# Initial row-major state rebuilt on the tensor engine through the spare PSUM bank, with a new split of turns, fills and weight preparation over the steps

A Trainium2 kernel in raw Bass, reviewed for correctness before it was run.

## The reference

~~~python
import numpy as np
import jax
import jax.numpy as jnp
def _softmax(x, axis=-1):
    return jax.nn.softmax(x, axis=axis)
def _gelu(x):
    return jax.nn.gelu(x, approximate=True)
def _silu(x):
    return jax.nn.silu(x)
def _sigmoid(x):
    return jax.nn.sigmoid(x)
def _layernorm(x, axis=-1, eps=1e-05):
    m = jnp.mean(x, axis=axis, keepdims=True)
    v = jnp.var(x, axis=axis, keepdims=True)
    return (x - m) / jnp.sqrt(v + eps)
def _scatter_add(tgt, idx, src, axis=0):
    return tgt.at[idx].add(src)
def _segment_sum(src, seg, n):
    return jax.ops.segment_sum(src, seg, n)
kernel_name = 'mk_rec_standalone_d1_rec_r8_596371'
def setup_inputs(seed: int=0):
    np.random.seed(seed)
    _w = jnp.asarray
    def _rec_inputs():
        import jax
        import jax.numpy as jnp
        _rk = jax.random.key(seed)
        r_state = -0.000928989 + 1.00043 * jax.random.normal(jax.random.fold_in(_rk, 1), (2048, 256), jnp.float32)
        r_token = jax.random.randint(jax.random.fold_in(_rk, 2), (2048,), 49, 31986, jnp.int32)
        return (r_state, r_token)
    r_state, r_token = _rec_inputs()
    def _L0_rec_setup():
        import jax, jax.numpy as jnp
        import numpy as np
        VOCAB = 4000
        HIDDEN = 256
        NLAYERS = 6
        BATCH = 512
        key = jax.random.key(seed)
        k1, k2, k3, k4 = jax.random.split(key, 4)
        state = jax.random.normal(k1, (BATCH, HIDDEN), dtype=jnp.float32)
        token = jax.random.randint(k2, (BATCH,), 0, VOCAB, dtype=jnp.int32)
        ih = jax.random.normal(k3, (NLAYERS, VOCAB, HIDDEN), dtype=jnp.float32) * 0.02
        hh = jax.random.normal(k4, (NLAYERS, HIDDEN, HIDDEN), dtype=jnp.float32) * 0.02
        return {'state': state, 'token': token, 'ih': ih, 'hh': hh}
    _L0_rec_all = _L0_rec_setup()
    _L0_rec_in = {k: v for k, v in _L0_rec_all.items() if k in ('ih', 'hh')}
    del _L0_rec_all
    return {'r_state': r_state, 'r_token': r_token, 'L0_rec_ih': _L0_rec_in['ih'], 'L0_rec_hh': _L0_rec_in['hh']}
def reference(r_state, r_token, L0_rec_ih, L0_rec_hh):
    import jax
    import jax.numpy as jnp
    def _L0_rec_ref(state, token, ih, hh):
        import jax, jax.numpy as jnp
        import numpy as np
        VOCAB = 4000
        HIDDEN = 256
        NLAYERS = 6
        BATCH = 512
        n_layers = ih.shape[0]
        for i in range(n_layers):
            gate = ih[i][token]
            state = jnp.tanh(state + jnp.matmul(state, hh[i]) * gate)
        return state
    y = _L0_rec_ref(r_state, r_token, L0_rec_ih, L0_rec_hh)
    return y
_drawn_inputs = setup_inputs
def setup_inputs(seed=0):
    import zlib
    import numpy as np
    out = dict(_drawn_inputs(seed))
    spreads = {}
    factors = {'L0_rec_ih': 3.854, 'L0_rec_hh': 3.835}
    for name, (base, spread) in spreads.items():
        noise = np.random.default_rng([zlib.crc32(name.encode()), seed]).standard_normal(out[name].shape)
        drawn = base * np.exp(spread * noise) if base else spread * noise
        out[name] = jnp.asarray(drawn.astype(out[name].dtype))
    for name, factor in factors.items():
        out[name] = (out[name] * factor).astype(out[name].dtype)
    return out
~~~

## The kernel before

This version passed the check below.

~~~python
import concourse.bass as bass
from concourse import mybir
from contextlib import ExitStack
def gated_recurrence(nc, token, state_cols, state_rows, weights, gate_rows, out):
    fp32, fp16 = mybir.dt.float32, mybir.dt.float16
    i32, u32 = mybir.dt.int32, mybir.dt.uint32
    ALU = mybir.AluOpType
    ACT = mybir.ActivationFunctionType
    P = 128
    ROWS = token.shape[0]
    LAYERS, _, KC, HID = weights.shape
    VOCAB = gate_rows.shape[0] - (P - 1)
    TILES = ROWS // P
    PAIR = 2
    PAIRS = TILES // PAIR
    LAST = LAYERS - 1
    SPLIT = LAYERS - 1
    order = [(l, q) for l in range(LAYERS) for q in range(PAIRS)]
    at = {lq: i for i, lq in enumerate(order)}
    STEPS = len(order)
    END = STEPS - 1
    DMA_PAIRS = (1, 3, 5, 7)
    LAST_TURN = (LAST - 1, PAIRS - 1)
    TURN_LAG = 3
    HEAD_LAG, HEAD_ROWS_LAG = 3, 1
    REST_LAG, REST_ROWS_LAG = 4, 2
    LAST_ON_DVE = (3, 5, 7)
    WHOLE = 3
    ACT_FILLS = {-1: (4, 7, 10), 1: (12,), 3: (14,)}
    DVE_FILLS = {-1: (3, 5, 6, 8, 9), 0: (11,), 2: (13,), 3: (15,)}
    GROUPS = ((0, 1), (1, SPLIT))
    SUMS_AT = {0: 0, 2: 1, 3: 2, 4: 3, 5: 4}
    TOTALS_AT = {3: 0, 9: 1}
    HEADS_AT = {3: 0, 12: 1, 20: 2, 28: 3, 36: 4}
    RESTS_AT = {4: 0, 13: 1, 21: 2, 29: 3, 37: 4}
    WARM = 9
    TOP = 14
    STATE_SCALE = float(2 ** 15)
    MANTISSA, BIAS = 23, 127
    INDEX_STEPS, SCALE_STEPS = 3, 4
    LOAD_LAG = 3
    PRODUCTS, TURNED, COPIES = 3, 2, 2
    def by_dma(i):
        return order[i][0] < LAST and order[i][1] in DMA_PAIRS and order[i] != LAST_TURN
    def by_pe(i):
        return order[i][0] < LAST and not by_dma(i)
    def on_pool(i):
        layer, q = order[i]
        return layer > 0 and not (layer == LAST and q in LAST_ON_DVE)
    def pe_turns(i):
        return sum(by_pe(n) for n in range(i + 1))
    def dma_turns(i):
        return sum(by_dma(n) for n in range(i + 1))
    def pool_adds(i):
        return sum(on_pool(n) for n in range(i + 1))
    def vector_adds(i):
        return i + 1 - pool_adds(i)
    def landed(l, q):
        return 16 * (l + 1)
    def cuts(i):
        return [slice(j, j + 1) for j in range(PAIR)] if i == END else [slice(0, PAIR)]
    with ExitStack() as ctx:
        def sb(name, shape, dt):
            return ctx.enter_context(nc.sbuf_tensor(name, shape, dt))
        def ps(name, shape, dt):
            return ctx.enter_context(nc.psum_tensor(name, shape, dt))
        def sem(name):
            return ctx.enter_context(nc.semaphore(name))
        state = sb("state", [P, TILES, HID], fp32)
        first_cols = sb("first_cols", [P, PAIRS, KC, PAIR * P], fp32)
        split_cols = sb("split_cols", [P, PAIRS, 2, PAIR, KC, P], fp16)
        split_rows = sb("split_rows", [P, PAIRS, 2, PAIR, HID], fp16)
        gates = sb("gates", [P, TILES, LAYERS, HID], fp32)
        last_row = sb("last_row", [P, LAYERS * HID], fp32)
        sums = sb("sums", [P, PAIRS, PAIR, HID], fp32)
        w_full = sb("w_full", [P, LAYERS, KC * HID], fp32)
        w_head = sb("w_head", [P, SPLIT, KC * HID], fp16)
        w_rest = sb("w_rest", [P, SPLIT, KC * HID], fp16)
        w_abs = sb("w_abs", [P, KC * HID], fp32)
        w_sum = sb("w_sum", [P, SPLIT], fp32)
        w_total = sb("w_total", [P, SPLIT], fp32)
        w_expo = sb("w_expo", [P, SPLIT], i32)
        w_up = sb("w_up", [P, SPLIT], i32)
        w_down = sb("w_down", [P, SPLIT], i32)
        ones = sb("ones", [P, P], fp32)
        ident = sb("ident", [P, P], fp32)
        tok = sb("tok", [P, TILES], i32)
        wrap = sb("wrap", [P, TILES], fp32)
        tok_wrapped = sb("tok_wrapped", [P, TILES], fp32)
        index = sb("index", [P, TILES], u32)
        limit = sb("limit", [P, 1], i32)
        limit_f = sb("limit_f", [P, 1], fp32)
        products = [ps(f"products{n}", [P, PAIR, HID], fp32) for n in range(PRODUCTS)]
        turned = [ps(f"turned{n}", [P, PAIR, KC, P], fp32) for n in range(TURNED)]
        copies = [ps(f"copies{n}", [P, PAIR, HID], fp32) for n in range(COPIES)]
        spare = ps("spare", [P, PAIR, HID], fp32)
        tok_in = sem("tok_in")
        last_in = sem("last_in")
        w_in = [sem(f"w_in{l}") for l in range(LAYERS)]
        cols_in = [sem(f"cols_in{q}") for q in range(PAIRS)]
        rows_in = [sem(f"rows_in{q}") for q in range(PAIRS)]
        gates_in = [sem(f"gates_in{q}") for q in range(PAIRS)]
        act_filled = sem("act_filled")
        vector_filled = sem("vector_filled")
        ident_zero = sem("ident_zero")
        ident_ready = sem("ident_ready")
        limit_ready = sem("limit_ready")
        ones_ready = sem("ones_ready")
        index_steps = sem("index_steps")
        scale_steps = sem("scale_steps")
        w_sum_ready = sem("w_sum_ready")
        total_ready = sem("total_ready")
        w_head_ready = sem("w_head_ready")
        w_rest_ready = sem("w_rest_ready")
        product_ready = sem("product_ready")
        gated_ready = sem("gated_ready")
        vector_added = sem("vector_added")
        pool_added = sem("pool_added")
        state_ready = sem("state_ready")
        turned_ready = sem("turned_ready")
        turned_in = [sem(f"turned_in{q}") for q in range(PAIRS)]
        copy_ready = sem("copy_ready")
        head_ready = sem("head_ready")
        rest_ready = sem("rest_ready")
        head_rows_ready = sem("head_rows_ready")
        rest_rows_ready = sem("rest_rows_ready")
        stored = sem("stored")
        def pair_rows(t, q):
            return t[:, PAIR * q:PAIR * (q + 1), :]
        def product_bank(i, cut):
            return spare if cut.stop - cut.start < PAIR and cut.start > 0 else products[i % PRODUCTS]
        def turned_bank(i):
            return turned[(pe_turns(i) - 1) % TURNED]
        def copy_bank(i):
            return copies[(dma_turns(i) - 1) % COPIES]
        block = ctx.enter_context(nc.Block())
        @block.sync
        def _(sp):
            def load_cols(q):
                sp.dma_start(first_cols[:, q].rearrange("p c r -> p (c r)"),
                             state_cols[q].rearrange("k c r -> k (c r)")).then_inc(cols_in[q], 16)
            def load_rows(q):
                sp.dma_start(pair_rows(state, q), pair_rows(state_rows, q)).then_inc(rows_in[q], 16)
            def load_weights(l):
                sp.dma_start(w_full[:, l], weights[l].rearrange("p c n -> p (c n)")).then_inc(w_in[l], 16)
            sp.dma_start(tok[:, :], token.rearrange("(p t) -> p t", t=TILES)).then_inc(tok_in, 16)
            sp.dma_start(last_row[:, :], gate_rows[VOCAB - 1:]).then_inc(last_in, 16)
            load_cols(0)
            load_weights(0)
            load_cols(1)
            load_rows(0)
            for i in range(STEPS):
                if i + 2 < PAIRS:
                    sp.wait_ge(product_ready, i + 1)
                    load_cols(i + 2)
                    load_rows(i + 1)
                    if i == 0:
                        load_weights(1)
                    elif i <= 2:
                        load_weights(2 * i)
                        load_weights(2 * i + 1)
                elif i + 2 == PAIRS:
                    load_rows(i + 1)
                if i >= LOAD_LAG and by_dma(i - LOAD_LAG):
                    q = order[i - LOAD_LAG][1]
                    sp.wait_ge(rest_rows_ready, dma_turns(i - LOAD_LAG))
                    sp.dma_start_transpose(split_cols[:, q].rearrange("p s j k r -> p (s j k) r"),
                                           split_rows[:, q].rearrange("p s j n -> p (s j n)")).then_inc(turned_in[q], 16)
            out_v = out.rearrange("(p t) h -> p t h", t=TILES)
            stores = 0
            for i in range(STEPS):
                layer, q = order[i]
                if layer == LAST:
                    for n, cut in enumerate(cuts(i)):
                        stores += 1
                        sp.wait_ge(state_ready, i + 1 + n)
                        sp.dma_start(pair_rows(out_v, q)[:, cut], pair_rows(state, q)[:, cut]).then_inc(stored, 16)
            sp.wait_ge(stored, 16 * stores)
        @block.gpsimd
        def _(pool):
            nc.gpsimd.iota(limit[:, :], pattern=[[0, 1]], base=VOCAB - 1, channel_multiplier=1).then_inc(limit_ready, 1)
            nc.gpsimd.memset(ident[:, :], 0.0).then_inc(ident_zero, 1)
            pool.wait_ge(ident_zero, 1)
            nc.gpsimd.affine_select(out=ident[:, :], in_=ident[:, :], compare_op=ALU.not_equal, fill=1.0,
                                    base=0, pattern=[[-1, P]], channel_multiplier=1).then_inc(ident_ready, 1)
            pool.wait_ge(index_steps, INDEX_STEPS)
            by_act = [t for tiles in ACT_FILLS.values() for t in tiles]
            by_vector = [t for tiles in DVE_FILLS.values() for t in tiles]
            for t in range(TILES):
                offset = bass.IndirectOffsetOnAxis(ap=index[:, t:t + 1], axis=0)
                row = gates[:, t].rearrange("p l h -> p (l h)")
                if t < WHOLE:
                    pool.indirect_dma_start(row, None, gate_rows, offset).then_inc(gates_in[t // PAIR], 16)
                    continue
                if t in by_act:
                    pool.wait_ge(act_filled, by_act.index(t) + 1)
                else:
                    pool.wait_ge(vector_filled, by_vector.index(t) + 1)
                pool.indirect_dma_start(row, None, gate_rows, offset, bounds_check=VOCAB - 1,
                                        oob_is_err=False).then_inc(gates_in[t // PAIR], 16)
            for i in range(STEPS):
                if on_pool(i):
                    q = order[i][1]
                    pool.wait_ge(gated_ready, i + 1)
                    nc.gpsimd.tensor_tensor(sums[:, q], sums[:, q], pair_rows(state, q),
                                            ALU.add).then_inc(pool_added, 1)
        @block.tensor
        def _(pe):
            def first_product(q, j, bank):
                for k in range(KC):
                    last = nc.tensor.matmul(bank[:, j, :], first_cols[:, q, k, j * P:(j + 1) * P],
                                            w_full[:, 0, k * HID:(k + 1) * HID],
                                            start=(k == 0), stop=(k == KC - 1))
                return last
            def split_product(l, q, j, bank):
                terms = [(s, w, k) for k in range(KC) for s, w in ((0, w_head), (0, w_rest), (1, w_head))]
                for n, (s, w, k) in enumerate(terms):
                    last = nc.tensor.matmul(bank[:, j, :], split_cols[:, q, s, j, k, :],
                                            w[:, l - 1, k * HID:(k + 1) * HID],
                                            start=(n == 0), stop=(n == len(terms) - 1))
                return last
            def product(i):
                layer, q = order[i]
                if layer == 0:
                    pe.wait_ge(cols_in[q], 16)
                    if i == 0:
                        pe.wait_ge(w_in[0], 16)
                elif by_dma(at[layer - 1, q]):
                    pe.wait_ge(turned_in[q], landed(layer - 1, q))
                else:
                    pe.wait_ge(rest_ready, pe_turns(at[layer - 1, q]))
                if layer > 0 and q == 0:
                    pe.wait_ge(w_rest_ready, layer)
                if i >= PRODUCTS:
                    pe.wait_ge(gated_ready, i + 1 - PRODUCTS)
                for cut in cuts(i):
                    bank = product_bank(i, cut)
                    for j in range(cut.start, cut.stop):
                        last = first_product(q, j, bank) if layer == 0 else split_product(layer, q, j, bank)
                    last.then_inc(product_ready, 1)
            def turn(i):
                q = order[i][1]
                pe.wait_ge(state_ready, i + 1)
                if pe_turns(i) > TURNED:
                    pe.wait_ge(rest_ready, pe_turns(i) - TURNED)
                for j in range(PAIR):
                    for k in range(KC):
                        last = nc.tensor.transpose(turned_bank(i)[:, j, k, :],
                                                   state[:, PAIR * q + j, k * P:(k + 1) * P], ident[:, :])
                last.then_inc(turned_ready, 1)
            def totals(group):
                lo, hi = GROUPS[group]
                pe.wait_ge(w_sum_ready, hi)
                nc.tensor.matmul(spare[:, 0, lo:hi], ones[:, :], w_sum[:, lo:hi],
                                 start=True, stop=True).then_inc(total_ready, 1)
            pe.wait_ge(ones_ready, 1)
            for _ in range(WARM):
                nc.tensor.matmul(spare[:, 0, 0:P], ones[:, :], ones[:, :], start=True, stop=True)
            pe.wait_ge(ident_ready, 1)
            for i in range(STEPS):
                product(i)
                if i in TOTALS_AT:
                    totals(TOTALS_AT[i])
                if i >= TURN_LAG and by_pe(i - TURN_LAG):
                    turn(i - TURN_LAG)
        @block.scalar
        def _(act):
            def fill(t):
                act.wait_ge(last_in, 16)
                nc.scalar.activation(gates[:, t].rearrange("p l h -> p (l h)"), last_row[:, :],
                                     ACT.Copy).then_inc(act_filled, 1)
            def w_sums(l):
                act.wait_ge(w_in[1 + l], 16)
                if l >= 1:
                    act.wait_ge(w_sum_ready, l)
                nc.scalar.activation(w_abs[:, :], w_full[:, 1 + l, :], ACT.Abs,
                                     accum_out=w_sum[:, l:l + 1]).then_inc(w_sum_ready, 1)
            def w_make_head(l):
                act.wait_ge(scale_steps, (1 if l == 0 else 2) * SCALE_STEPS)
                nc.scalar.activation(w_head[:, l, :], w_full[:, 1 + l, :], ACT.Copy,
                                     scale=w_up[:, :].bitcast(fp32)[:, l:l + 1]).then_inc(w_head_ready, 1)
            def make_head(i):
                q = order[i][1]
                act.wait_ge(turned_ready, pe_turns(i))
                nc.scalar.activation(split_cols[:, q, 0], turned_bank(i)[:, :, :, :], ACT.Copy,
                                     scale=STATE_SCALE).then_inc(head_ready, 1)
            def make_head_rows(i):
                q = order[i][1]
                act.wait_ge(copy_ready, dma_turns(i))
                nc.scalar.activation(split_rows[:, q, 0], copy_bank(i)[:, :, :], ACT.Copy,
                                     scale=STATE_SCALE).then_inc(head_rows_ready, 1)
            def new_state(i):
                q = order[i][1]
                if on_pool(i):
                    act.wait_ge(pool_added, pool_adds(i))
                else:
                    act.wait_ge(vector_added, vector_adds(i))
                for n, cut in enumerate(cuts(i)):
                    if n >= 1:
                        act.wait_ge(vector_added, vector_adds(i) + n)
                    nc.scalar.activation(pair_rows(state, q)[:, cut], sums[:, q, cut], ACT.Tanh).then_inc(state_ready, 1)
                if by_dma(i):
                    if dma_turns(i) > COPIES:
                        act.wait_ge(rest_rows_ready, dma_turns(i) - COPIES)
                    nc.scalar.activation(copy_bank(i)[:, :, :], sums[:, q], ACT.Tanh).then_inc(copy_ready, 1)
            for t in ACT_FILLS[-1]:
                fill(t)
            for i in range(STEPS):
                if i >= HEAD_LAG and by_pe(i - HEAD_LAG):
                    make_head(i - HEAD_LAG)
                if i >= HEAD_ROWS_LAG and by_dma(i - HEAD_ROWS_LAG):
                    make_head_rows(i - HEAD_ROWS_LAG)
                new_state(i)
                for t in ACT_FILLS.get(i, ()):
                    fill(t)
                if i in SUMS_AT:
                    w_sums(SUMS_AT[i])
                if i in HEADS_AT:
                    w_make_head(HEADS_AT[i])
        @block.vector
        def _(dve):
            def fill(t):
                dve.wait_ge(last_in, 16)
                nc.vector.tensor_copy(gates[:, t].rearrange("p l h -> p (l h)"),
                                      last_row[:, :]).then_inc(vector_filled, 1)
            def scales(group):
                lo, hi = GROUPS[group]
                done = group * SCALE_STEPS
                dve.wait_ge(total_ready, group + 1)
                nc.vector.tensor_scalar(w_total[:, lo:hi], spare[:, 0, lo:hi], 2.0 ** -90, None,
                                        ALU.max).then_inc(scale_steps, 1)
                dve.wait_ge(scale_steps, done + 1)
                nc.vector.tensor_scalar(w_expo[:, lo:hi], w_total[:, lo:hi].bitcast(i32), 0x7F800000, None,
                                        ALU.bitwise_and).then_inc(scale_steps, 1)
                dve.wait_ge(scale_steps, done + 2)
                nc.vector.tensor_scalar(w_up[:, lo:hi], w_expo[:, lo:hi], -1.0,
                                        float((2 * BIAS + TOP) << MANTISSA),
                                        ALU.mult, ALU.add).then_inc(scale_steps, 1)
                nc.vector.tensor_scalar(w_down[:, lo:hi], w_expo[:, lo:hi], -float((TOP + 15) << MANTISSA), None,
                                        ALU.add).then_inc(scale_steps, 1)
            def w_make_rest(l):
                dve.wait_ge(w_head_ready, l + 1)
                nc.vector.scalar_tensor_tensor(out=w_rest[:, l, :], in0=w_full[:, 1 + l, :],
                                               scalar=w_up[:, :].bitcast(fp32)[:, l:l + 1], in1=w_head[:, l, :],
                                               op0=ALU.mult, op1=ALU.subtract).then_inc(w_rest_ready, 1)
            def gated(i, n, cut):
                layer, q = order[i]
                dve.wait_ge(product_ready, i + 1 + n)
                if layer == 0:
                    dve.wait_ge(gates_in[q], 16 * PAIR)
                product = product_bank(i, cut)[:, cut]
                g = pair_rows(gates, q)[:, cut, layer, :]
                if layer == 0:
                    nc.vector.tensor_tensor(sums[:, q, cut], product, g, ALU.mult).then_inc(gated_ready, 1)
                else:
                    down = w_down[:, :].bitcast(fp32)[:, layer - 1:layer]
                    nc.vector.scalar_tensor_tensor(out=sums[:, q, cut], in0=product, scalar=down, in1=g,
                                                   op0=ALU.mult, op1=ALU.mult).then_inc(gated_ready, 1)
            def add_state(i, n, cut):
                layer, q = order[i]
                dve.wait_ge(gated_ready, i + 1 + n)
                if layer == 0:
                    dve.wait_ge(rows_in[q], 16)
                nc.vector.tensor_tensor(sums[:, q, cut], sums[:, q, cut], pair_rows(state, q)[:, cut],
                                        ALU.add).then_inc(vector_added, 1)
            def make_rest(i):
                q = order[i][1]
                dve.wait_ge(head_ready, pe_turns(i))
                nc.vector.scalar_tensor_tensor(out=split_cols[:, q, 1], in0=turned_bank(i)[:, :, :, :],
                                               scalar=STATE_SCALE, in1=split_cols[:, q, 0], op0=ALU.mult,
                                               op1=ALU.subtract).then_inc(rest_ready, 1)
            def make_rest_rows(i):
                q = order[i][1]
                dve.wait_ge(head_rows_ready, dma_turns(i))
                nc.vector.scalar_tensor_tensor(out=split_rows[:, q, 1], in0=copy_bank(i)[:, :, :], scalar=STATE_SCALE,
                                               in1=split_rows[:, q, 0], op0=ALU.mult,
                                               op1=ALU.subtract).then_inc(rest_rows_ready, 1)
            nc.vector.memset(ones[:, :], 1.0).then_inc(ones_ready, 1)
            dve.wait_ge(limit_ready, 1)
            nc.vector.tensor_copy(limit_f[:, :], limit[:, :]).then_inc(limit_ready, 1)
            dve.wait_ge(tok_in, 16)
            nc.vector.tensor_scalar(wrap[:, :], tok[:, :], 0.0, float(VOCAB), ALU.is_lt,
                                    ALU.mult).then_inc(index_steps, 1)
            dve.wait_ge(index_steps, 1)
            nc.vector.tensor_tensor(tok_wrapped[:, :], tok[:, :], wrap[:, :], ALU.add).then_inc(index_steps, 1)
            dve.wait_ge(index_steps, 2)
            dve.wait_ge(limit_ready, 2)
            nc.vector.tensor_scalar(index[:, :], tok_wrapped[:, :], 0.0, limit_f[:, 0:1], ALU.max,
                                    ALU.min).then_inc(index_steps, 1)
            for t in DVE_FILLS[-1]:
                fill(t)
            for i in range(STEPS):
                for n, cut in enumerate(cuts(i)):
                    gated(i, n, cut)
                    if n == 0 and i >= REST_LAG and by_pe(i - REST_LAG):
                        make_rest(i - REST_LAG)
                    if n == 0 and i >= REST_ROWS_LAG and by_dma(i - REST_ROWS_LAG):
                        make_rest_rows(i - REST_ROWS_LAG)
                    if not on_pool(i):
                        add_state(i, n, cut)
                for t in DVE_FILLS.get(i, ()):
                    fill(t)
                if i in TOTALS_AT:
                    scales(TOTALS_AT[i])
                if i in RESTS_AT:
                    w_make_rest(RESTS_AT[i])
def kernel(**inputs):
    import numpy as _np
    import concourse.bacc as _bacc
    from concourse import mybir as _mybir
    from concourse.bass_utils import run_bass_kernel_spmd as _run
    state = _np.asarray(inputs["r_state"])
    token = _np.asarray(inputs["r_token"])
    ih = _np.asarray(inputs["L0_rec_ih"])
    hh = _np.asarray(inputs["L0_rec_hh"])
    rows, hid = state.shape
    layers, vocab, _ = ih.shape
    tiles, chunks = rows // 128, hid // 128
    gate_rows = ih.transpose(1, 0, 2).reshape(vocab, layers * hid)
    gate_rows = _np.concatenate([gate_rows, _np.repeat(gate_rows[-1:], 127, axis=0)])
    host = {
        "token": token,
        "state_cols": state.reshape(128, tiles // 2, 2, chunks, 128).transpose(1, 4, 3, 2, 0).reshape(
            tiles // 2, 128, chunks, 256),
        "state_rows": state.reshape(128, tiles, hid),
        "weights": hh.reshape(layers, chunks, 128, hid).transpose(0, 2, 1, 3),
        "gate_rows": gate_rows,
    }
    nc = _bacc.Bacc("TRN2", target_bir_lowering=False, num_devices=1)
    arrays, args = {}, []
    for name, a in host.items():
        a = _np.ascontiguousarray(a)
        arrays[f"in_{name}"] = a
        args.append(nc.dram_tensor(f"in_{name}", a.shape, _mybir.dt.from_np(a.dtype), kind="ExternalInput").ap())
    args.append(nc.dram_tensor("out_0", (rows, hid), _mybir.dt.float32, kind="ExternalOutput").ap())
    gated_recurrence(nc, *args)
    r = _run(nc, [arrays], core_ids=[0])
    return r.results[0]["out_0"]
~~~

## The change

The kernel stops loading the initial state twice. It keeps only the column layout in `first_cols`, and the tensor engine transposes each pair into the `spare` bank, where the layer-0 state add reads it directly. The freed load queue prefetches columns three pairs ahead and one weight layer per step. More pairs go through DMA transposes, and the fills and weight scaling are moved to fit the new timing, with the first group's weight total placed in a `turned` bank.

~~~diff
--- before.py
+++ after.py
@@ -1,8 +1,8 @@
 import concourse.bass as bass
 from concourse import mybir
 from contextlib import ExitStack
-def gated_recurrence(nc, token, state_cols, state_rows, weights, gate_rows, out):
+def gated_recurrence(nc, token, state_cols, weights, gate_rows, out):
     fp32, fp16 = mybir.dt.float32, mybir.dt.float16
     i32, u32 = mybir.dt.int32, mybir.dt.uint32
     ALU = mybir.AluOpType
     ACT = mybir.ActivationFunctionType
@@ -18,27 +18,29 @@
     order = [(l, q) for l in range(LAYERS) for q in range(PAIRS)]
     at = {lq: i for i, lq in enumerate(order)}
     STEPS = len(order)
     END = STEPS - 1
-    DMA_PAIRS = (1, 3, 5, 7)
+    DMA_PAIRS = (1, 2, 4, 5, 7)
     LAST_TURN = (LAST - 1, PAIRS - 1)
     TURN_LAG = 3
+    ROWS_LAG = 2
     HEAD_LAG, HEAD_ROWS_LAG = 3, 1
     REST_LAG, REST_ROWS_LAG = 4, 2
-    LAST_ON_DVE = (3, 5, 7)
+    LAST_ON_DVE = (3, 5, 6, 7)
     WHOLE = 3
-    ACT_FILLS = {-1: (4, 7, 10), 1: (12,), 3: (14,)}
-    DVE_FILLS = {-1: (3, 5, 6, 8, 9), 0: (11,), 2: (13,), 3: (15,)}
+    ACT_FILLS = {-1: (4, 6, 9, 11, 13), 0: (14,), 1: (15,)}
+    DVE_FILLS = {-1: (3, 5, 7, 8, 10, 12)}
     GROUPS = ((0, 1), (1, SPLIT))
-    SUMS_AT = {0: 0, 2: 1, 3: 2, 4: 3, 5: 4}
-    TOTALS_AT = {3: 0, 9: 1}
-    HEADS_AT = {3: 0, 12: 1, 20: 2, 28: 3, 36: 4}
-    RESTS_AT = {4: 0, 13: 1, 21: 2, 29: 3, 37: 4}
+    SUMS_AT = {1: 0, 3: 1, 4: 2, 5: 3, 6: 4}
+    TOTALS_AT = {4: 0, 10: 1}
+    HEADS_AT = {5: 0, 13: 1, 21: 2, 29: 3, 37: 4}
+    RESTS_AT = {6: 0, 14: 1, 22: 2, 30: 3, 38: 4}
     WARM = 9
     TOP = 14
     STATE_SCALE = float(2 ** 15)
     MANTISSA, BIAS = 23, 127
     INDEX_STEPS, SCALE_STEPS = 3, 4
+    AHEAD = 3
     LOAD_LAG = 3
     PRODUCTS, TURNED, COPIES = 3, 2, 2
     def by_dma(i):
         return order[i][0] < LAST and order[i][1] in DMA_PAIRS and order[i] != LAST_TURN
@@ -97,9 +99,9 @@
         tok_in = sem("tok_in")
         last_in = sem("last_in")
         w_in = [sem(f"w_in{l}") for l in range(LAYERS)]
         cols_in = [sem(f"cols_in{q}") for q in range(PAIRS)]
-        rows_in = [sem(f"rows_in{q}") for q in range(PAIRS)]
+        rows_ready = sem("rows_ready")
         gates_in = [sem(f"gates_in{q}") for q in range(PAIRS)]
         act_filled = sem("act_filled")
         vector_filled = sem("vector_filled")
         ident_zero = sem("ident_zero")
@@ -130,38 +132,31 @@
         def product_bank(i, cut):
             return spare if cut.stop - cut.start < PAIR and cut.start > 0 else products[i % PRODUCTS]
         def turned_bank(i):
             return turned[(pe_turns(i) - 1) % TURNED]
+        def totals_bank(group):
+            return spare[:, 0, :] if group > 0 else turned[TURNED - 1][:, 0, 0, :]
         def copy_bank(i):
             return copies[(dma_turns(i) - 1) % COPIES]
         block = ctx.enter_context(nc.Block())
         @block.sync
         def _(sp):
             def load_cols(q):
                 sp.dma_start(first_cols[:, q].rearrange("p c r -> p (c r)"),
                              state_cols[q].rearrange("k c r -> k (c r)")).then_inc(cols_in[q], 16)
-            def load_rows(q):
-                sp.dma_start(pair_rows(state, q), pair_rows(state_rows, q)).then_inc(rows_in[q], 16)
             def load_weights(l):
                 sp.dma_start(w_full[:, l], weights[l].rearrange("p c n -> p (c n)")).then_inc(w_in[l], 16)
             sp.dma_start(tok[:, :], token.rearrange("(p t) -> p t", t=TILES)).then_inc(tok_in, 16)
             sp.dma_start(last_row[:, :], gate_rows[VOCAB - 1:]).then_inc(last_in, 16)
             load_cols(0)
             load_weights(0)
-            load_cols(1)
-            load_rows(0)
-            for i in range(STEPS):
-                if i + 2 < PAIRS:
+            for q in range(1, AHEAD):
+                load_cols(q)
+            for i in range(STEPS):
+                if i + AHEAD < PAIRS:
                     sp.wait_ge(product_ready, i + 1)
-                    load_cols(i + 2)
-                    load_rows(i + 1)
-                    if i == 0:
-                        load_weights(1)
-                    elif i <= 2:
-                        load_weights(2 * i)
-                        load_weights(2 * i + 1)
-                elif i + 2 == PAIRS:
-                    load_rows(i + 1)
+                    load_cols(i + AHEAD)
+                    load_weights(i + 1)
                 if i >= LOAD_LAG and by_dma(i - LOAD_LAG):
                     q = order[i - LOAD_LAG][1]
                     sp.wait_ge(rest_rows_ready, dma_turns(i - LOAD_LAG))
                     sp.dma_start_transpose(split_cols[:, q].rearrange("p s j k r -> p (s j k) r"),
@@ -242,24 +237,38 @@
                 q = order[i][1]
                 pe.wait_ge(state_ready, i + 1)
                 if pe_turns(i) > TURNED:
                     pe.wait_ge(rest_ready, pe_turns(i) - TURNED)
+                elif pe_turns(i) == TURNED:
+                    pe.wait_ge(scale_steps, 1)
                 for j in range(PAIR):
                     for k in range(KC):
                         last = nc.tensor.transpose(turned_bank(i)[:, j, k, :],
                                                    state[:, PAIR * q + j, k * P:(k + 1) * P], ident[:, :])
                 last.then_inc(turned_ready, 1)
+            def turn_first(q):
+                if q >= 1:
+                    pe.wait_ge(vector_added, q)
+                for j in range(PAIR):
+                    for k in range(KC):
+                        last = nc.tensor.transpose(spare[:, j, k * P:(k + 1) * P],
+                                                   first_cols[:, q, k, j * P:(j + 1) * P], ident[:, :])
+                last.then_inc(rows_ready, 1)
             def totals(group):
                 lo, hi = GROUPS[group]
                 pe.wait_ge(w_sum_ready, hi)
-                nc.tensor.matmul(spare[:, 0, lo:hi], ones[:, :], w_sum[:, lo:hi],
+                if group > 0:
+                    pe.wait_ge(vector_added, PAIRS)
+                nc.tensor.matmul(totals_bank(group)[:, lo:hi], ones[:, :], w_sum[:, lo:hi],
                                  start=True, stop=True).then_inc(total_ready, 1)
             pe.wait_ge(ones_ready, 1)
             for _ in range(WARM):
                 nc.tensor.matmul(spare[:, 0, 0:P], ones[:, :], ones[:, :], start=True, stop=True)
             pe.wait_ge(ident_ready, 1)
             for i in range(STEPS):
                 product(i)
+                if 0 <= i - ROWS_LAG < PAIRS:
+                    turn_first(i - ROWS_LAG)
                 if i in TOTALS_AT:
                     totals(TOTALS_AT[i])
                 if i >= TURN_LAG and by_pe(i - TURN_LAG):
                     turn(i - TURN_LAG)
@@ -326,9 +335,9 @@
             def scales(group):
                 lo, hi = GROUPS[group]
                 done = group * SCALE_STEPS
                 dve.wait_ge(total_ready, group + 1)
-                nc.vector.tensor_scalar(w_total[:, lo:hi], spare[:, 0, lo:hi], 2.0 ** -90, None,
+                nc.vector.tensor_scalar(w_total[:, lo:hi], totals_bank(group)[:, lo:hi], 2.0 ** -90, None,
                                         ALU.max).then_inc(scale_steps, 1)
                 dve.wait_ge(scale_steps, done + 1)
                 nc.vector.tensor_scalar(w_expo[:, lo:hi], w_total[:, lo:hi].bitcast(i32), 0x7F800000, None,
                                         ALU.bitwise_and).then_inc(scale_steps, 1)
@@ -359,10 +368,11 @@
             def add_state(i, n, cut):
                 layer, q = order[i]
                 dve.wait_ge(gated_ready, i + 1 + n)
                 if layer == 0:
-                    dve.wait_ge(rows_in[q], 16)
-                nc.vector.tensor_tensor(sums[:, q, cut], sums[:, q, cut], pair_rows(state, q)[:, cut],
+                    dve.wait_ge(rows_ready, q + 1)
+                old = spare if layer == 0 else pair_rows(state, q)
+                nc.vector.tensor_tensor(sums[:, q, cut], sums[:, q, cut], old[:, cut],
                                         ALU.add).then_inc(vector_added, 1)
             def make_rest(i):
                 q = order[i][1]
                 dve.wait_ge(head_ready, pe_turns(i))
@@ -421,9 +431,8 @@
     host = {
         "token": token,
         "state_cols": state.reshape(128, tiles // 2, 2, chunks, 128).transpose(1, 4, 3, 2, 0).reshape(
             tiles // 2, 128, chunks, 256),
-        "state_rows": state.reshape(128, tiles, hid),
         "weights": hh.reshape(layers, chunks, 128, hid).transpose(0, 2, 1, 3),
         "gate_rows": gate_rows,
     }
     nc = _bacc.Bacc("TRN2", target_bir_lowering=False, num_devices=1)
~~~

## The check

The check is the build for the chip, then a run in the instruction-level simulator with its race detector on. The run must end, and the outputs must be finite and agree with the reference within bounds. The ways it can end:

A. it passes
B. a data race: two accesses to the same memory (SBUF, PSUM or DRAM) that nothing orders, a PSUM bank conflict among them
C. a semaphore race: a wait that different increments can meet, or an increment or clear that is not ordered with a wait and can change what the wait sees
D. deadlock or hang: instructions wait on each other for ever, whether the build finds the cycle, the simulator stops, or the run times out
E. NaN or inf turns up in an output or on the way
F. wrong values: finite, but they differ from the reference by more than the check allows
G. a read of memory that was never written or still holds another tile's data, or an access out of bounds
H. the build refuses the kernel: no space, an operand or instruction that the hardware rules do not allow, or a check of the builder such as low-precision accumulation
I. the chip stops the program with an error

## The review, before the run

**Layout.** The host builds `state_cols` as (q, h, c, j, p). The transpose of `first_cols[:, q, k, j*P:(j+1)*P]` is therefore [p, h], which is what `spare[:, j, k*P:(k+1)*P]` should hold. `add_state` reads one PSUM and one SBUF operand, which the Vector engine allows. `state` is no longer loaded; its first access is the layer-0 tanh write, so nothing unwritten is read.

**`spare`.** PE writes it in `turn_first(q)` and DVE reads it in `add_state(q)` after `dve.wait_ge(rows_ready, q + 1)`. The next overwrite waits on `pe.wait_ge(vector_added, q)`. All layer-0 adds run on DVE, so that count means pair q-1 has been read. `totals(1)` waits for `vector_added` 8. The warm-up matmuls precede on the same engine. Ordered.

**`turned[1]`.** `totals(0)` writes it at PE step 4, and `scales(0)` reads it after `total_ready`. Its first turn is step 3's, with `pe_turns` 2, issued at PE step 6 behind `pe.wait_ge(scale_steps, 1)`. Ordered.

**Fills.** ACT takes 4, 6, 9, 11, 13, 14, 15 and DVE takes 3, 5, 7, 8, 10, 12. Together they cover 3..15 once, in the order Pool waits for them.

**Loads.** Columns 1 and 2 are issued up front, and columns 3..7 with weights 1..5 at SP steps 0..4. Each later load waits only for an earlier product. Complete.

**Progress across engines.** This deserves the least trust, because DVE now depends on PE work that PE issues two steps later. The PE loop runs `product(i)` first, then `turn_first(i - ROWS_LAG)`. So `add_state(q)` on DVE needs PE to have passed `product(q + 2)`.

- Early steps: `product(i)` for i >= 3 needs `gated_ready` i-2, which DVE has reached. `totals(0)` needs `w_sum_ready` 1, produced at ACT step 1 after `add_state(1)`; that add needs `turn_first(1)` at PE step 3. Fine.
- PE step 6: `turn(3)` needs `state_ready` 4 and `scale_steps` 1. `scales(0)` runs at the end of DVE step 4, after `add_state(4)`, whose rows come from `turn_first(4)`, earlier in PE step 6. Fine.
- PE step 7: `turn_first(5)` brings `rows_ready` to 6. DVE finishes step 5.
- DVE step 6: `gated(6)` and `make_rest_rows(4)` can run. `add_state(6)` then waits for `rows_ready` 7, which only `turn_first(6)` supplies, at PE step 8.
- PE step 8: `product(8)` is layer 1, pair 0, and comes before `turn_first(6)`. It executes `pe.wait_ge(w_rest_ready, layer)` with value 1.
- The first `w_rest_ready` increment is `w_make_rest(0)`. `RESTS_AT = {6: 0, ...}` places it at the end of DVE step 6, after `add_state(6)`.

This closes a cycle. PE at `product(8)` waits for `w_make_rest(0)`, which sits behind `add_state(6)` in DVE's in-order stream. `add_state(6)` waits for `turn_first(6)`, which sits behind `product(8)` on PE. `rows_ready` stays at 6 and `w_rest_ready` at 0. No other engine increments either, and timing cannot change the outcome.

The old version put `w_make_rest(0)` at step 4 and took rows from DMA, so it had no such edge. Placing `w_make_rest(0)` at DVE step 5, or issuing `turn_first` before `product`, would break the cycle.

**Before the stall.** No unordered access was found in steps 0..7. Split products, scales and tanh keep their formulas, and an fp32 transpose through `ident` was already in use. Eight banks are allocated, as before. The argument list matches the new signature, and no reference to `state_rows` or `rows_in` remains.

Chances: A 3%, B 2%, C 1%, D 91%, E 0.5%, F 1%, G 0.5%, H 0.5%, I 0.5%.

Forecast: D

## The result

The version deadlocked.

~~~text
DeadlockException: Deadlock detected!
simulate(): machine quiescent with 20 timeline(s) still parked — deadlock:
  core 0 I-1105: parked on SemWait { wait: SyncWait { sync_type: semaphore, id: 139, ant_name: Some("vector_added"), wait_mode: sem_ge_imm, wait_value: Some(7), wait_reg: None }, receive_overhead_ns: 8 }
  core 0 I-1107: parked on DeviceAcquire { device: Engine { engine: Activation, component: WAIT_STAGE }, role: OTHER, parts: DeviceParts { mask: 65535, mode: 0 } }
  core 0 I-1389: parked on SemWait { wait: SyncWait { sync_type: semaphore, id: 116, ant_name: Some("rows_ready"), wait_mode: sem_ge_imm, wait_value: Some(7), wait_reg: None }, receive_overhead_ns: 7 }
  core 0 I-1391: parked on DeviceAcquire { device: Engine { engine: DVE, component: WAIT_STAGE }, role: OTHER, parts: DeviceParts { mask: 65535, mode: 0 } }
  core 0 I-1393: parked on DeviceAcquire { device: Engine { engine: DVE, component: WAIT_STAGE }, role: OTHER, parts: DeviceParts { mask: 65535, mode: 0 } }
  core 0 I-211: parked on SemWait { wait: SyncWait { sync_type: semaphore, id: 138, ant_name: Some("gated_ready"), wait_mode: sem_ge_imm, wait_value: Some(9), wait_reg: None }, receive_overhead_ns: 35 }
  core 0 I-213: parked on DeviceAcquire { device: Engine { engine: Pool, component: WAIT_STAGE }, role: OTHER, parts: DeviceParts { mask: 65535, mode: 0 } }
  core 0 I-215: parked on DeviceAcquire { device: Engine { engine: Pool, component: WAIT_STAGE }, role: OTHER, parts: DeviceParts { mask: 65535, mode: 0 } }
  core 0 I-217: parked on DeviceAcquire { device: Engine { engine: Pool, component: WAIT_STAGE }, role: OTHER, parts: DeviceParts { mask: 65535, mode: 0 } }
  core 0 I-219: parked on DeviceAcquire { device: Engine { engine: Pool, component: WAIT_STAGE }, role: OTHER, parts: DeviceParts { mask: 65535, mode: 0 } }
  core 0 I-221: parked on DeviceAcquire { device: Engine { engine: Pool, component: WAIT_STAGE }, role: OTHER, parts: DeviceParts { mask: 65535, mode: 0 } }
  core 0 I-223: parked on DeviceAcquire { device: Engine { engine: Pool, component: WAIT_STAGE }, role: OTHER, parts: DeviceParts { mask: 65535, mode: 0 } }
  core 0 I-225: parked on DeviceAcquire { device: Engine { engine: Pool, component: WAIT_STAGE }, role: OTHER, parts: DeviceParts { mask: 65535, mode: 0 } }
  core 0 I-227: parked on DeviceAcquire { device: Engine { engine: Pool, component: WAIT_STAGE }, role: OTHER, parts: DeviceParts { mask: 65535, mode: 0 } }
  core 0 I-235: parked on DeviceAcquire { device: Engine { engine: Pool, 
~~~

## The repair

A later version passed the same check. Against the failing version:

~~~diff
--- before.py
+++ after.py
@@ -32,8 +32,9 @@
     GROUPS = ((0, 1), (1, SPLIT))
     SUMS_AT = {1: 0, 3: 1, 4: 2, 5: 3, 6: 4}
     TOTALS_AT = {4: 0, 10: 1}
-    HEADS_AT = {5: 0, 13: 1, 21: 2, 29: 3, 37: 4}
-    RESTS_AT = {6: 0, 14: 1, 22: 2, 30: 3, 38: 4}
+    SCALES_AT = {3: 0, 10: 1}
+    HEADS_AT = {4: 0, 13: 1, 21: 2, 29: 3, 37: 4}
+    RESTS_AT = {5: 0, 14: 1, 22: 2, 30: 3, 38: 4}
     WARM = 9
     TOP = 14
     STATE_SCALE = float(2 ** 15)
@@ -410,8 +411,8 @@
                         add_state(i, n, cut)
                 for t in DVE_FILLS.get(i, ()):
                     fill(t)
-                if i in TOTALS_AT:
-                    scales(TOTALS_AT[i])
+                if i in SCALES_AT:
+                    scales(SCALES_AT[i])
                 if i in RESTS_AT:
                     w_make_rest(RESTS_AT[i])
 def kernel(**inputs):
~~~

## Which parts matter

Each of these was run through the same check:

- only the part of the repair at lines 35 to 36 (from `HEADS_AT = {5: 0, 13: 1, 21: 2, 29: 3, 37: 4}`) of the failing version: passed the check

## Why

The fault is a cycle between the tensor engine (PE) and the Vector engine (DVE). Each engine's program order puts the thing the other needs behind the thing it is waiting for.

**PE side.** In each trip the code runs `product(i)` and only then `turn_first(i - ROWS_LAG)`, with `ROWS_LAG = 2`. Trips 2 to 7 run `turn_first(0)` to `turn_first(5)`, so `rows_ready` reaches 6. `turn_first(6)` is in trip 8, behind `product(8)`.

With eight pairs, `product(8)` is layer 1, pair 0. Its wait on `rest_ready` for 1 is met by `make_rest(0)` in DVE trip 4. It then runs `pe.wait_ge(w_rest_ready, layer)` with the value 1.

**DVE side.** The first `w_rest_ready` increment comes from `w_make_rest(0)`. `RESTS_AT = {6: 0, ...}` puts it at the end of DVE trip 6, behind `add_state(6)`. That add runs `dve.wait_ge(rows_ready, q + 1)` with the value 7.

So `add_state(6)` waits for `turn_first(6)`, which PE holds behind `product(8)`. `product(8)` waits for `w_make_rest(0)`, which DVE holds behind `add_state(6)`. No other engine increments either semaphore.

**The tool message.** It shows `rows_ready` parked at 7, which is `add_state(6)`. It shows `vector_added` at 7, which is `new_state(6)` on ACT (`vector_adds(6)` is 7). It shows `gated_ready` at 9, which is Pool's first add, at step 8. The last two are followers of the stalled DVE. The list breaks off in the Pool entries, so the parked PE wait is not visible. That PE stands at `w_rest_ready` is counted from the code.

**The repair.** The part at lines 35 to 36 alone passed the check. It changes `HEADS_AT` to `{4: 0, ...}` and `RESTS_AT` to `{5: 0, ...}`.

With `RESTS_AT` at 5, `w_make_rest(0)` follows `add_state(5)`. That add needs `rows_ready` 6, from `turn_first(5)` in PE trip 7. PE trip 7 precedes `product(8)`, so `w_rest_ready` can reach 1 before PE needs it. Then `product(8)` passes and `turn_first(6)` releases `add_state(6)`. This removes the cycle itself; no wait was dropped or weakened.

The two lines were run together, so the runs do not separate them. By counting, `HEADS_AT` was not in the cycle: ACT had already passed `w_make_head(0)` at the end of its trip 5, having stalled in trip 6. With `HEADS_AT` left at 5, `w_make_rest(0)` in DVE trip 5 would wait for ACT trip 5. That trip needs `add_state(5)`, which is earlier on DVE, so changing `RESTS_AT` alone should also suffice (not run). Moving the head one step earlier keeps it one step ahead of the rest.

`SCALES_AT` moves `scales(0)` from the end of DVE trip 4 to the end of trip 3. The version without it passed, so it is not needed to remove the deadlock. The evidence does not say what it was for.

## On a chip

A chip would very likely hang too, because the cycle lies in two in-order instruction streams and two semaphores, and no timing breaks it. The Trainium skill's "Debugging Trainium Hangs" names an unsatisfiable set of semaphore waits as a cause of kernel hangs. The rest follows from the code; no chip run is shown.

## The review in hindsight

The review forecast D and named the cycle. The part of the tool's list that is printed shows the DVE side of it, and the repair bears out the PE side. The deciding step was to follow the new DVE-on-PE dependency past layer 0. It noted that `turn_first(6)` sits in PE trip 8 behind `product(8)`, then asked what `product(8)` itself waits for.

Its figure of `rows_ready` stuck at 6 agrees with the tool's parked wait for 7. Its suggested remedy, `w_make_rest(0)` at DVE step 5, is what the repaired `RESTS_AT` does. Its other remedy, issuing `turn_first` before `product`, has not been run.

One small gap: it did not mention that `product(8)` first waits on `rest_ready`. That wait is met in DVE trip 4, so the conclusion does not change.

## What to carry to other kernels

When a value that came by DMA is now produced by a compute engine, its consumer gains an edge to that engine's whole program order, including every wait in front of the producing instruction. Write down in which trip each side issues its instruction, and follow the lag across the phase boundary, here from layer 0 into layer 1, where `product` gains a wait that its layer-0 form lacks. Check step tables such as `RESTS_AT` against those trips: moving the first entries of `HEADS_AT` and `RESTS_AT` by a single step decided here between a deadlock and a pass.
